# A change to a kernel

A Trainium2 kernel in raw Bass. Each change is traced through the code before it is run; then its result is given, and at the end why.

## The inputs

The reference program's inputs, by name, type and shape:

~~~text
L0_attn_normalized_resid_pre: float32 [16, 512, 128]
L0_attn_Qs: float32 [16, 128, 64]
L0_attn_Qbs: float32 [16, 64]
L0_attn_Ks: float32 [16, 128, 64]
L0_attn_Kbs: float32 [16, 64]
L0_attn_Vs: float32 [16, 128, 64]
L0_attn_Vbs: float32 [16, 64]
L0_attn_O: float32 [16, 64, 128]
L0_attn_Ob: float32 [128]
L0_ffn_w_gate: float32 [352, 128]
L0_ffn_w_up: float32 [352, 128]
L0_ffn_w_down: float32 [128, 352]
~~~

## The kernel

This version passes the check below. Parts that the changes do not touch are left out, as marked.

~~~python
import concourse.bass as bass
from concourse import mybir
from contextlib import ExitStack
def preln_block_kernel(nc, x, wq, bq, wk, bk, wv, bv, wo, bo, w_gate, w_up, w_down, out):
    f32, f32r, i32 = mybir.dt.float32, mybir.dt.float32r, mybir.dt.int32
    bf16 = mybir.dt.bfloat16
    ALU, ACT, AX = mybir.AluOpType, mybir.ActivationFunctionType, mybir.AxisListType
    NB, SEQ, D = x.shape
    NH, _, DH = wq.shape
    NI = w_gate.shape[0]
# ... lines 11 to 31 stand in the diff
    TURNS = NB // 2 - 1
    xv = x.rearrange("b (j p) d -> b p j d", p=P)
    ov = out.rearrange("b (j p) d -> (b j) p d", p=P)
    ctx = ExitStack()
    with ctx:
        def sb(name, shape, dt=f32):
            return ctx.enter_context(nc.sbuf_tensor(name, shape, dt))
        def sem(name):
            return ctx.enter_context(nc.semaphore(name))
        wq_in = sb("wq_in", [P, NH, DH])
        wk_in = sb("wk_in", [P, NH, DH])
# ... lines 43 to 51 left out
        ident = sb("ident", [P, P])
        diff = sb("diff", [P, P])
        unit0 = sb("unit0", [1, P])
        mask = sb("mask", [P, SEQ], bf16)
# ... lines 56 to 58 left out
        a_hi = sb("a_hi", [P, NH, P], f32r)
        a_lo = sb("a_lo", [P, NH, P], f32r)
        va_hi = sb("va_hi", [P, NH * DH], f32r)
        va_lo = sb("va_lo", [P, NH * DH], f32r)
        wgT = sb("wgT", [P, NI])
        wuT = sb("wuT", [P, NI])
        wdT = sb("wdT", [P, len(ICH), D])
        x_in = sb("x_in", [P, 2, NT, D])
        xstat = sb("xstat", [P, NT, 6])
        xmv = sb("xmv", [P, NT, 2])
        xvar = sb("xvar", [P, NT])
        xrstd = sb("xrstd", [P, NT])
# ... lines 71 to 85 stand in the diff
        fstat = sb("fstat", [P, 6])
        fmv = sb("fmv", [P, 2])
        fvar = sb("fvar", [P, 1])
        frstd = sb("frstd", [P, 1])
        fn = sb("fn", [P, D])
        xq = sb("xq", [P, D])
        xqT = sb("xqT", [P, P])
        th = sb("th", [P, NI])
        ha = sb("ha", [P, NI])
        hh = sb("hh", [P, NI])
        hq = sb("hq", [P, NI])
        hqT = sb("hqT", [P, len(ICH), P])
        y_out = sb("y_out", [P, 2, D])
        q_max = sb("q_max", [P, HBLK])
        q_scale = sb("q_scale", [P, HBLK])
        q_rec = sb("q_rec", [P, HBLK])
# ... lines 102 to 109 stand in the diff
        consts_set, diff_set = sem("consts_set"), sem("diff_set")
        dve_set = sem("dve_set")
        qk_done, qa_set, ka_set = sem("qk_done"), sem("qa_set"), sem("ka_set")
        am_done, ahi_set, alo_set = sem("am_done"), sem("ahi_set"), sem("alo_set")
        vw_done, vahi_set, valo_set = sem("vw_done"), sem("vahi_set"), sem("valo_set")
        wquant, wt_done, wt_taken = sem("wquant"), sem("wt_done"), sem("wt_taken")
        x_loaded, x_stats, x_rstd, x_normed = sem("x_loaded"), sem("x_stats"), sem("x_rstd"), sem("x_normed")
        xt_done, xhi_done, xlo_done = sem("xt_done"), sem("xhi_done"), sem("xlo_done")
        v_done, v_taken = sem("v_done"), sem("v_taken")
# ... lines 119 to 129 stand in the diff
        gate_done, tanh_done, gate_taken = sem("gate_done"), sem("tanh_done"), sem("gate_taken")
        up_done, h_done, hquant = sem("up_done"), sem("h_done"), sem("hquant")
        ht_done, ht_taken, down_done, y_done = sem("ht_done"), sem("ht_taken"), sem("down_done"), sem("y_done")
        stored = [sem("stored0"), sem("stored1")]
# ... lines 134 to 136 left out
            def due(self, lead, limit, every=1, phase=0):
                n = self.t + lead - phase
                if n % every:
                    return None
                k = n // every
                if self.turn is None and not 0 <= k < limit:
                    return None
                return k
# ... lines 145 to 148 left out
        def wait(eng, s, sm, k, every=1, each=1):
            if s.turn is None:
                if k > 0:
                    eng.wait_ge(sm, each * k)
            else:
                assert k > 0
                eng.wait_ge(sm, s.n(k, every, each))
        def wait_alone(eng, s, sm, k, every=1, each=1):
            wait(eng, s, sm, k, every, each)
            eng.sem_inc(passed, 1)
        def walk(eng, do):
            for t in range(-LOAD, 0):
                do(Slot(t))
            with eng.Fori(0, TURNS) as turn:
                for t in range(PERIOD):
                    do(Slot(t, turn))
            for t in range(TURNS * PERIOD, HEADS):
                do(Slot(t))
        def ring_users(s):
            users = []
# ... lines 169 to 198 stand in the diff
        passes = -len(first_turn) % RING
        users_seen, ring_at = [], {}
        for t in [*PRO, *range(PERIOD), *range(TURNS * PERIOD, HEADS)]:
            for user in ring_users(Slot(t, 0 if 0 <= t < PERIOD else None)):
                ring_at[t, user[0]] = len(users_seen)
# ... lines 204 to 214 stand in the diff
                at -= RING
            if at < 0:
                return
            t, (_, k, sm, every) = users_seen[at]
            if s.turn is None and 0 <= t < PERIOD:
                k += (TURNS - 1) * PERIOD // every
            wait(nc.tensor, s, sm, k + 1, every)
        in_turn = len(first_turn) + passes
        begin = ring_at[0, "S0"]
        for n in range(1, 2 * RING + 1):
# ... lines 225 to 228 left out
        def _(sp):
            sp.sem_inc(stored[0], 16)
            sp.sem_inc(stored[1], 16)
            for dst, src in ((wq_in, wq), (wk_in, wk), (wv_in, wv)):
                sp.dma_start(dst[:, :, :], src.rearrange("h d k -> d h k")).then_inc(ld_w, 16)
            for dst, src in ((bq_row, bq), (bk_row, bk), (bv_row, bv)):
                sp.dma_start(dst[:, :], src.rearrange("(o h) k -> o (h k)", o=1)).then_inc(ld_w, 16)
            sp.dma_start(wo_sb[:, :, :], wo.rearrange("(p a) k d -> (a k) p d", a=2)).then_inc(ld_w, 16)
            sp.dma_start(bo_col[:, :], bo.rearrange("(d o) -> d o", o=1)).then_inc(ld_w, 16)
            for dst, src in ((wg_in, w_gate), (wu_in, w_up)):
                for c, (a, m) in enumerate(ICH):
                    sp.dma_start(dst[0:m, c, :], src[a:a + m, :]).then_inc(ld_f, 16)
            sp.dma_start(wd_in[:, :], w_down).then_inc(ld_f, 16)
            def do(s):
                b = s.due(LOAD, NB, NH)
                if b is not None:
# ... lines 245 to 257 stand in the diff
                    wait_alone(sp, s, y_done, f + 1, 4)
                    sp.dma_start(dst, y_out[:, f % 2, :]).then_inc(stored[f % 2], 16)
            walk(sp, do)
            sp.wait_ge(stored[0], 16 * (TILES // 2 + 1))
            sp.wait_ge(stored[1], 16 * (TILES // 2 + 1))
        @block.gpsimd
        def _(pool):
            nc.gpsimd.memset(ident[:, :], 1.0)
            nc.gpsimd.memset(half_pow[:, :], -0.5)
            nc.gpsimd.memset(unit0[:, :], 0.0)
            nc.gpsimd.memset(mask[:, :], 0.0)
            pool.drain()
            nc.gpsimd.memset(unit0[0:1, 0:1], 1.0)
            nc.gpsimd.affine_select(ident[:, :], ident[:, :], pattern=[[-1, P]], compare_op=ALU.is_equal,
                                    fill=0.0, base=0, channel_multiplier=1)
            nc.gpsimd.affine_select(mask[:, SEQ - P:SEQ], mask[:, SEQ - P:SEQ], pattern=[[-1, P]],
                                    compare_op=ALU.is_ge, fill=MASKED, base=0, channel_multiplier=1)
            pool.drain()
            nc.gpsimd.tensor_copy(diff[:, :], ident[:, :])
            pool.drain()
            nc.gpsimd.memset(diff[0:1, :], -1.0)
            pool.drain()
            nc.gpsimd.memset(diff[:, 0:1], 0.0)
# ... lines 281 to 287 stand in the diff
                    wait_alone(pool, s, x_stats, b + 1, NH)
                    nc.gpsimd.tensor_scalar(xvar[:, :], xmv[:, :, 1], EPS, None, ALU.add)
                    pool.drain()
                    nc.gpsimd.tensor_tensor(xrstd[:, :], xvar[:, :], half_pow[:, :], ALU.pow).then_inc(x_rstd, 1)
                if f is not None:
                    wait_alone(pool, s, f_stats, f + 1, 4)
                    nc.gpsimd.tensor_scalar(fvar[:, :], fmv[:, 1:2], EPS, None, ALU.add)
# ... lines 295 to 307 stand in the diff
            for p in range(NPAIR + 1):
                if p < NPAIR:
                    act.wait_ge(qk_done, p + 1)
                    if p >= 2:
                        act.wait_ge(am_done, p - 1)
                    nc.scalar.activation(qa[:, p % 2, :], qk_bank[p % 2][:, 0:P], ACT.Copy,
                                         scale=DH ** -0.5).then_inc(qa_set, 1)
                if p >= 1:
                    act.wait_ge(am_done, p)
                    for a in range(2):
                        last = nc.scalar.activation(a_hi[:, 2 * p - 2 + a, :], am_bank[(p - 1) % 2][a][:, 0:P],
                                                    ACT.Copy)
                    last.then_inc(ahi_set, 1)
            for n in range(2):
                act.wait_ge(vw_done, n + 1)
                nc.scalar.activation(va_hi[:, 512 * n:512 * n + 512], qk_bank[n][:, :],
# ... lines 324 to 339 stand in the diff
                        nc.scalar.activation(dst[:, :], bank_of(s, kind)[:, 0:NI], ACT.Copy).then_inc(wt_taken, 1)
                    act.wait_ge(wt_done, 3)
# ... lines 342 to 396 stand in the diff
                    nc.scalar.activation(attnT[:, :], acc[:, :], ACT.Identity,
                                         bias=bo_col[:, 0:1]).then_inc(attn_taken, 1)
            walk(act, do)
        @block.vector
        def _(dve):
            def blocks(ap):
                return ap.rearrange("p (n k) -> p n k", k=BLK)
            def over_block(ap, m, nb):
                return ap.rearrange("p (n o) -> p n o", o=1).to_broadcast([m, nb, BLK])
            def fp4_scale(src, m, nb):
                nc.vector.tensor_reduce(q_max[0:m, 0:nb], blocks(src), AX.X, ALU.max, apply_absolute_value=True)
                dve.drain()
                nc.vector.tensor_scalar(q_scale[0:m, 0:nb], q_max[0:m, 0:nb], 1.0 / 6.0, 1e-12, ALU.mult, ALU.max)
                dve.drain()
                nc.vector.reciprocal(q_rec[0:m, 0:nb], q_scale[0:m, 0:nb])
                dve.drain()
            def fp4_units(src, m, nb):
# ... lines 414 to 417 left out
                dve.drain()
                nc.vector.tensor_scalar(e.bitcast(i32), y.bitcast(i32), EXPONENT, None, ALU.bitwise_and)
                dve.drain()
                nc.vector.tensor_scalar(e, e, 1.0, None, ALU.max)
                dve.drain()
            def fp4_round(dst, m, nb):
                n = nb * BLK
                y, e = q_y[0:m, 0:n], q_e[0:m, 0:n]
                nc.vector.scalar_tensor_tensor(y, e, ROUND, y, ALU.mult, ALU.add)
                dve.drain()
                nc.vector.scalar_tensor_tensor(y, e, -ROUND, y, ALU.mult, ALU.add)
# ... lines 429 to 437 stand in the diff
                    if p >= 2:
                        dve.wait_ge(am_done, p - 1)
                    nc.vector.tensor_copy(ka[:, p % 2, :], qk_bank[p % 2][:, P:2 * P]).then_inc(ka_set, 1)
                if p >= 1:
                    dve.wait_ge(ahi_set, p)
                    for a in range(2):
                        last = nc.vector.tensor_tensor(a_lo[:, 2 * p - 2 + a, :], am_bank[(p - 1) % 2][a][:, 0:P],
                                                       a_hi[:, 2 * p - 2 + a, :].bitcast(f32), ALU.subtract)
                    last.then_inc(alo_set, 1)
# ... lines 447 to 451 left out
            pieces = [(m, w[0:m, c, :], XBLK) for w in (wg_in, wu_in) for c, (a, m) in enumerate(ICH)]
            pieces.append((P, wd_in[:, :], HBLK))
            def do(s):
                if s.turn is None and 0 <= s.t - WQUANT < len(pieces):
                    m, w, nb = pieces[s.t - WQUANT]
                    dve.wait_ge(ld_f, 16 * len(pieces))
                    dve.drain()
# ... lines 459 to 492 stand in the diff
                    nc.vector.tensor_tensor(x1[:, b % 2, :, :], bank_of(s, "fin")[:, :].rearrange("p (j d) -> p j d", d=D),
                                            x_in[:, b % 2, :, :], ALU.add).then_inc(x1_done, 1)
                f = s.due(FDOWN, TILES, 4)
                if f is not None:
                    wait(dve, s, down_done, f + 1, 4)
                    wait(dve, s, stored[f % 2], f // 2 + 1, 8, 16)
                    nc.vector.tensor_tensor(y_out[:, f % 2, :], bank_of(s, "down")[:, 0:D], x1[:, f // NT % 2, f % NT, :],
                                            ALU.add).then_inc(y_done, 1)
                row_max(1)
                fq, f1, f2 = s.due(FQUANT, TILES, 4), s.due(FH1, TILES, 4), s.due(FH2, TILES, 4)
                if fq is not None:
                    fp4_units(fn[:, :], P, XBLK)
                if f1 is not None:
                    wait(dve, s, h_done, f1 + 1, 4)
                    fp4_scale(hh[:, :], P, HBLK)
                if f2 is not None:
                    wait(dve, s, ht_done, f2, 4)
                    fp4_round(hq[:, :], P, HBLK).then_inc(hquant, 1)
# ... lines 511 to 517 stand in the diff
                    wait(dve, s, xhi_done, b + 1, NH)
                    nc.vector.tensor_tensor(x_lo[:, b % 2, :], bank_of(s, "xT")[:, :], x_hi[:, b % 2, :].bitcast(f32),
                                            ALU.subtract).then_inc(xlo_done, 1)
                row_max(2)
                f = s.due(FUP, TILES, 4)
                if f is not None:
                    wait(dve, s, tanh_done, f + 1, 4)
                    nc.vector.scalar_tensor_tensor(ha[:, :], th[:, :], 1.0, bank_of(s, "gate")[:, 0:NI], ALU.add,
                                                   ALU.mult).then_inc(gate_taken, 1)
                    wait(dve, s, gate_taken, f + 1, 4)
                    wait(dve, s, up_done, f + 1, 4)
                    nc.vector.scalar_tensor_tensor(hh[:, :], ha[:, :], 0.5, bank_of(s, "up")[:, 0:NI], ALU.mult,
                                                   ALU.mult).then_inc(h_done, 1)
                b = s.due(XSTAT, NB, NH)
                if b is not None:
                    wait(dve, s, x_loaded, b + 1, NH, 16)
                    for j in range(NT):
                        nc.vector.bn_stats(xstat[:, j, :], x_in[:, b % 2, j, :])
                    dve.drain()
                    for j in range(NT):
                        last = nc.vector.bn_aggr(xmv[:, j, :], xstat[:, j, :])
                    last.then_inc(x_stats, 1)
                b = s.due(XNORM, NB, NH)
                if b is not None:
                    wait(dve, s, x_rstd, b + 1, NH)
                    wait(dve, s, xt_done, b, NH)
                    for j in range(NT):
                        last = nc.vector.tensor_scalar(xn[:, j, 1:D], x_in[:, b % 2, j, 1:D], xmv[:, j, 0:1],
                                                       xrstd[:, j:j + 1], ALU.subtract, ALU.mult)
                    last.then_inc(x_normed, 1)
                fs = s.due(FSCALE, TILES, 4)
                if fs is not None:
# ... lines 550 to 552 left out
                    dve.drain()
                    fp4_scale(fn[:, :], P, XBLK)
                if fq is not None:
                    wait(dve, s, xqt_done, fq, 4)
                    fp4_round(xq[:, :], P, XBLK).then_inc(f_quant, 1)
# ... lines 558 to 560 left out
                if f is not None:
                    if f % NT == 0:
                        wait(dve, s, x1_done, f // NT + 1, NH)
                    nc.vector.bn_stats(fstat[:, :], x1[:, f // NT % 2, f % NT, :])
                    dve.drain()
# ... lines 566 to 568 left out
        def _(pe):
            def split3(dst, st, mv):
                nc.tensor.matmul(dst, st[0], mv[0], start=True, stop=False)
                nc.tensor.matmul(dst, st[0], mv[1], start=False, stop=False)
                return nc.tensor.matmul(dst, st[1], mv[0], start=False, stop=True)
            pe.wait_ge(ld_w, 16 * 8)
            pe.wait_ge(consts_set, 1)
            for p in range(NPAIR + 1):
                if p < NPAIR:
# ... lines 578 to 580 left out
                    for w, row, at in ((wq_in, bq_row, 0), (wk_in, bk_row, P)):
                        nc.tensor.matmul(qk_bank[p % 2][:, at:at + P], w[:, 2 * p:2 * p + 2, :], diff[:, :],
                                         start=True, stop=False)
                        last = nc.tensor.matmul(qk_bank[p % 2][:, at:at + P], row[0:1, P * p:P * p + P],
                                                unit0[0:1, :], start=False, stop=True)
                    last.then_inc(qk_done, 1)
                if p >= 1:
# ... lines 588 to 591 left out
                    for a in range(2):
                        last = nc.tensor.matmul(am_bank[(p - 1) % 2][a][:, 0:P],
                                                qa[DH * a:DH * a + DH, (p - 1) % 2, :],
                                                ka[DH * a:DH * a + DH, (p - 1) % 2, :], start=True, stop=True)
                    last.then_inc(am_done, 1)
# ... lines 597 to 600 left out
                                 start=False, stop=True).then_inc(vw_done, 1)
            pe.wait_ge(alo_set, NPAIR)
# ... lines 603 to 653 stand in the diff
                        wait_bank_free(s, kind)
                        for c, (a, m) in enumerate(ICH):
                            last = nc.tensor.transpose(bank_of(s, kind)[:, a:a + m], w[0:m, c, :], ident[0:m, 0:m])
                        last.then_inc(wt_done, 1)
                    wait_bank_free(s, "wd")
                    for c, (a, m) in enumerate(ICH):
# ... lines 660 to 683 stand in the diff
                    wait_bank_free(s, "down")
                    for c, (a, m) in enumerate(ICH):
# ... lines 686 to 698 stand in the diff
                    wait_bank_free(s, "xT")
                    for j in range(NT):
                        last = nc.tensor.transpose(bank_of(s, "xT")[:, P * j:P * j + P], xn[:, j, :], ident[:, :])
                    last.then_inc(xt_done, 1)
                vc = s.due(VPROJ, NB * NH)
                if vc is not None and vc % NH < 2 * NT:
                    vb, c = vc // NH, vc % NH
                    j, n = c // 2, c % 2
                    if c == 0:
                        wait(pe, s, xlo_done, vb + 1, NH)
# ... lines 709 to 740 stand in the diff
                    if p % NPAIR == 0:
# ... lines 742 to 747 stand in the diff
def kernel(**inputs):
    import numpy as _np
# ... lines 750 to 754 left out
    for name in _INS:
        a = _np.ascontiguousarray(inputs[name])
        arrays[f"in_{name}"] = a
        args.append(nc.dram_tensor(f"in_{name}", a.shape, _mybir.dt.from_np(a.dtype), kind="ExternalInput").ap())
# ... lines 759 to 762 left out
~~~

## The check

Each version is built for the chip and then run in the instruction-level simulator with its race detector on. The run must end, and the outputs must be finite and agree with the reference within bounds. A version can fail by a data race, a semaphore race, a deadlock, NaN or inf, wrong values, a read of memory that it has not written, or a refusal by the build. The simulator fills memory that was never written with NaN and refuses most reads of bytes that still belong to an earlier tile.

## Change 1, to the kernel above

~~~diff
--- before.py
+++ after.py
@@ -11,21 +11,22 @@
     P = 128
     NT = SEQ // P
     NPAIR = NH // 2
-    HEADS, PAIRS, GROUPS, TILES = NB * NH, NB * NPAIR, NB * NH // 4, NB * NT
+    HEADS, PAIRS, TILES = NB * NH, NB * NPAIR, NB * NT
     ICH = [(a, min(P, NI - a)) for a in range(0, NI, P)]
     BLK = 16
     XBLK, HBLK = D // BLK, NI // BLK
-    EPS, MASKED = 1e-5, -1e30
+    EPS, MASKED = 1e-5, 1e30
     ROUND = 1.5 * 2 ** 22
     SHRINK = 1 - 2.0 ** -22
     EXPONENT = 0x7F800000
     S_CHUNKS = [[(3, 0, 512)], [(2, 0, 384), (0, 384, 128)], [(1, 0, 256)]]
     T_CHUNKS = [[(0, 0, 512)], [(1, 0, 384), (3, 384, 128)], [(2, 0, 256)]]
     CHUNK_AT, CHUNK_LEN = [0, 512, 1024], [512, 512, 256]
-    P_AT = {j: CHUNK_AT[c] + o for c, ch in enumerate(T_CHUNKS) for j, o, _ in ch}
+    S_AT = {i: CHUNK_AT[c] + o for c, ch in enumerate(S_CHUNKS) for i, o, _ in ch}
+    T_AT = {j: CHUNK_AT[c] + o for c, ch in enumerate(T_CHUNKS) for j, o, _ in ch}
     PLEN = sum(CHUNK_LEN)
-    FIN, OPROJ, ZT, PV, SCORE, MAXT, MAXS, PROJ = 22, 23, 24, 25, 26, 30, 31, 33
-    VPROJ, XT, XNORM, XSTAT, LOAD = 34, 35, 36, 37, 39
+    FIN, OPROJ, PVB, PVA, PT, NORM, EXP, SCORE, PROJ = 22, 24, 25, 26, 27, 28, 29, 30, 32
+    VPROJ, XT, XNORM, XSTAT, LOAD = 33, 34, 35, 36, 38
     FSTAT, FSCALE, FQUANT, FUP, FH1, FH2, FTR, FDOWN = 7, 6, 5, 4, 3, 2, 1, 0
     WQUANT, WT = -16, -8
     PERIOD = 2 * NH
@@ -71,15 +72,14 @@
         xn = sb("xn", [P, NT, D])
         x_hi = sb("x_hi", [P, 2, SEQ], f32r)
         x_lo = sb("x_lo", [P, 2, SEQ], f32r)
-        q_hi = sb("q_hi", [P, 8, SEQ], f32r)
-        q_lo = sb("q_lo", [P, 8, SEQ], f32r)
-        v1 = sb("v1", [P, 2, NT, NH, DH + 1])
-        rowmax = sb("rowmax", [P, 2, 4 * NT])
-        negmax = sb("negmax", [4 * NT, 2, P], f32r)
-        junk = sb("junk", [P, 2, NT, SEQ], bf16)
-        probs = sb("probs", [P, 2, PLEN])
-        rsum = sb("rsum", [P, NT])
-        zn = sb("zn", [P, 2, NT, 2 * DH])
+        q_hi = sb("q_hi", [P, 4, SEQ], f32r)
+        q_lo = sb("q_lo", [P, 4, SEQ], f32r)
+        v1 = sb("v1", [P, 2, NT, NH, DH])
+        sc = sb("sc", [P, 4, PLEN])
+        negmax = sb("negmax", [P, 4, NT])
+        rsum = sb("rsum", [P, 4, NT])
+        rinv = sb("rinv", [P, 4, NT])
+        pT = sb("pT", [P, 4, PLEN])
         zT = sb("zT", [P, 2, SEQ])
         attnT = sb("attnT", [P, SEQ])
         x1 = sb("x1", [P, 2, NT, D])
@@ -102,8 +102,8 @@
         q_y = sb("q_y", [P, NI])
         q_e = sb("q_e", [P, NI])
         bank = [ctx.enter_context(nc.psum_tensor(f"bank{i}", [P, 512], f32)) for i in range(8)]
-        RING = 7
-        acc = bank[7]
+        RING = 6
+        z_bank, acc = bank[6:8]
         qk_bank, am_bank = bank[0:2], [bank[2:4], bank[4:6]]
         passed = sem("passed")
         ld_w, ld_f = sem("ld_w"), sem("ld_f")
@@ -119,11 +119,10 @@
         proj_done, qhi_done, qlo_done = sem("proj_done"), sem("qhi_done"), sem("qlo_done")
         s_done = [sem(f"s_done{c}") for c in range(3)]
         s_maxed = [sem(f"s_maxed{c}") for c in range(3)]
-        maxt_done, neg_done, neg_placed = sem("maxt_done"), sem("neg_done"), sem("neg_placed")
-        t_done = [sem(f"t_done{c}") for c in range(3)]
-        exp_done = [sem(f"exp_done{c}") for c in range(3)]
-        masked, pv_done, z_normed = sem("masked"), sem("pv_done"), sem("z_normed")
-        zt_done, zt_taken, o_done, attn_taken = sem("zt_done"), sem("zt_taken"), sem("o_done"), sem("attn_taken")
+        exp_done, r_done, p_normed = sem("exp_done"), sem("r_done"), sem("p_normed")
+        pt_done = [sem(f"pt_done{c}") for c in range(3)]
+        pt_taken = [sem(f"pt_taken{c}") for c in range(3)]
+        z_done, zt_taken, o_done, attn_taken = sem("z_done"), sem("zt_taken"), sem("o_done"), sem("attn_taken")
         fin_done, x1_done = sem("fin_done"), sem("x1_done")
         f_stats, f_rstd, f_quant = sem("f_stats"), sem("f_rstd"), sem("f_quant")
         xqt_done, xqt_taken = sem("xqt_done"), sem("xqt_taken")
@@ -169,30 +168,27 @@
             def add(kind, k, sm, every=1):
                 if k is not None:
                     users.append((kind, k, sm, every))
-            hs, ht, fd = s.due(MAXS, HEADS), s.due(SCORE, HEADS), s.due(FUP, TILES, 4)
+            hs, hp, fd = s.due(SCORE, HEADS), s.due(PT, HEADS), s.due(FUP, TILES, 4)
             if s.t == WT:
                 for n, kind in enumerate(("wg", "wu", "wd")):
                     add(kind, n, wt_taken)
             add("S0", hs, s_maxed[0])
             add("fin", s.due(FIN, NB, NH, NH - 1), x1_done, NH)
-            add("T0", ht, exp_done[0])
-            add("xqT", fd, xqt_taken, 4)
+            add("P0", hp, pt_taken[0])
             add("hqT", s.due(FTR, TILES, 4), ht_taken, 4)
             add("down", s.due(FDOWN, TILES, 4), y_done, 4)
             add("S1", hs, s_maxed[1])
-            add("maxT", s.due(MAXT, GROUPS, 4, 3), neg_done, 4)
+            add("P1", hp, pt_taken[1])
+            add("proj", s.due(PROJ, HEADS), qlo_done)
             add("xT", s.due(XT, NB, NH), xlo_done, NH)
             vc = s.due(VPROJ, NB * NH)
             if vc is not None and vc % NH < 2 * NT:
                 add("v", vc // NH * 2 * NT + vc % NH, v_taken, 2)
-            add("proj", s.due(PROJ, HEADS), qlo_done)
-            add("T1", ht, exp_done[1])
             add("S2", hs, s_maxed[2])
+            add("xqT", fd, xqt_taken, 4)
             add("gate", fd, gate_taken, 4)
-            add("z", s.due(PV, HEADS), z_normed)
+            add("P2", hp, pt_taken[2])
             add("up", fd, h_done, 4)
-            add("T2", ht, exp_done[2])
-            add("zT", s.due(ZT, PAIRS, 2, 1), zt_taken, 2)
             return users
         PRO = range(-LOAD, 0)
         first_turn = [(t, user) for t in range(PERIOD) for user in ring_users(Slot(t, 0))]
@@ -204,11 +200,8 @@
                 users_seen.append((t, user))
             if t in range(4, 4 + 3 * passes, 3):
                 users_seen.append((t, None))
-        def bank_of(s, kind, before=0):
-            t = s.t - before
-            if s.t >= TURNS * PERIOD > t:
-                t -= (TURNS - 1) * PERIOD
-            return bank[ring_at[t, kind] % RING]
+        def bank_of(s, kind):
+            return bank[ring_at[s.t, kind] % RING]
         def wait_bank_free(s, kind):
             at = ring_at[s.t, kind] - RING
             while at >= 0 and users_seen[at][1] is None:
@@ -245,13 +238,6 @@
                     src = xv[b] if s.turn is None else xv[s.n(b, NH) & (NB - 1)]
                     wait_alone(sp, s, x1_done, b - 1, NH)
                     sp.dma_start(x_in[:, b % 2, :, :], src).then_inc(x_loaded, 16)
-                g = s.due(MAXT, GROUPS, 4, 3)
-                if g is not None:
-                    wait_alone(sp, s, neg_done, g + 1, 4)
-                    wait(sp, s, qlo_done, 4 * g + 4, 1)
-                    at = 4 * (g % 2)
-                    sp.dma_start(q_lo[0:1, at:at + 4, :].bitcast(f32),
-                                 negmax[:, g % 2, :].bitcast(f32)).then_inc(neg_placed, 16)
                 f = s.due(FDOWN, TILES, 4)
                 if f is not None:
                     dst = ov[f] if s.turn is None else ov[s.n(f, 4)]
@@ -281,7 +267,7 @@
             pool.drain()
             pool.sem_inc(consts_set, 1)
             def do(s):
-                h = s.due(SCORE, HEADS)
+                h = s.due(NORM, HEADS)
                 b = s.due(XSTAT, NB, NH)
                 f = s.due(FSTAT, TILES, 4)
                 if b is not None:
@@ -295,13 +281,11 @@
                     pool.drain()
                     nc.gpsimd.tensor_tensor(frstd[:, :], fvar[:, :], half_pow[:, 0:1], ALU.pow).then_inc(f_rstd, 1)
                 if h is not None:
-                    for c, chunk in enumerate(T_CHUNKS):
-                        wait_alone(pool, s, exp_done[c], h + 1)
-                        for j, _, _ in chunk:
-                            blk = probs[:, h % 2, P_AT[j]:P_AT[j] + P]
-                            last = nc.gpsimd.affine_select(blk, blk, pattern=[[1, P]], compare_op=ALU.is_ge,
-                                                           fill=0.0, base=0, channel_multiplier=-1)
-                    last.then_inc(masked, 1)
+                    wait_alone(pool, s, r_done, h + 1)
+                    for i in range(NT):
+                        p = sc[:, h % 4, S_AT[i]:S_AT[i] + P * (i + 1)]
+                        last = nc.gpsimd.tensor_scalar(p, p, rinv[:, h % 4, i:i + 1], None, ALU.mult)
+                    last.then_inc(p_normed, 1)
             walk(pool, do)
         @block.scalar
         def _(act):
@@ -324,16 +308,26 @@
                                      ACT.Copy).then_inc(vahi_set, 1)
             def do(s):
                 fd, ft = s.due(FUP, TILES, 4), s.due(FTR, TILES, 4)
-                h = s.due(SCORE, HEADS)
+                he, ht = s.due(EXP, HEADS), s.due(PT, HEADS)
                 def exp(c):
-                    if h is None:
+                    if he is None:
                         return
-                    wait(act, s, t_done[c], h + 1)
+                    wait(act, s, s_maxed[c], he + 1)
+                    for i, _, m in S_CHUNKS[c]:
+                        p = sc[:, he % 4, S_AT[i]:S_AT[i] + m]
+                        last = nc.scalar.activation(p, p, ACT.Exp, scale=-1.0, bias=negmax[:, he % 4, i:i + 1],
+                                                    accum_out=rsum[:, he % 4, i:i + 1])
+                    if c == 2:
+                        last.then_inc(exp_done, 1)
+                def take_probs(c):
+                    if ht is None:
+                        return
                     if c == 0:
-                        wait(act, s, pv_done, h - 1)
+                        wait(act, s, z_done, ht // 2 - 1, 2)
+                    wait(act, s, pt_done[c], ht + 1)
                     at, m = CHUNK_AT[c], CHUNK_LEN[c]
-                    nc.scalar.activation(probs[:, h % 2, at:at + m], bank_of(s, f"T{c}")[:, 0:m],
-                                         ACT.Exp).then_inc(exp_done[c], 1)
+                    nc.scalar.activation(pT[:, ht % 4, at:at + m], bank_of(s, f"P{c}")[:, 0:m],
+                                         ACT.Copy).then_inc(pt_taken[c], 1)
                 if s.t == WT:
                     for n, (kind, dst) in enumerate((("wg", wgT), ("wu", wuT))):
                         act.wait_ge(wt_done, n + 1)
@@ -342,55 +336,53 @@
                     for c, (a, m) in enumerate(ICH):
                         last = nc.scalar.activation(wdT[0:m, c, :], bank_of(s, "wd")[0:m, P * c:P * c + P], ACT.Copy)
                     last.then_inc(wt_taken, 1)
-                b = s.due(OPROJ, NB, NH, NH - 1)
-                if fd is not None:
-                    wait(act, s, xqt_done, fd + 1, 4)
-                    wait(act, s, up_done, fd, 4)
-                    nc.scalar.activation(xqT[:, :], bank_of(s, "xqT")[:, 0:P], ACT.Copy).then_inc(xqt_taken, 1)
+                take_probs(0)
                 if ft is not None:
                     wait(act, s, ht_done, ft + 1, 4)
                     wait(act, s, down_done, ft, 4)
                     nc.scalar.activation(hqT[:, 0:2, :], bank_of(s, "hqT")[:, 0:2 * P], ACT.Copy)
                     m = ICH[2][1]
-                    nc.scalar.activation(hqT[0:m, 2, :], bank_of(s, "hqT")[0:m, 2 * P:3 * P], ACT.Copy).then_inc(ht_taken, 1)
+                    nc.scalar.activation(hqT[0:m, 2, :], bank_of(s, "hqT")[0:m, 2 * P:3 * P],
+                                         ACT.Copy).then_inc(ht_taken, 1)
                 exp(0)
-                g = s.due(MAXT, GROUPS, 4, 3)
-                if g is not None:
-                    wait(act, s, maxt_done, g + 1, 4)
-                    wait(act, s, neg_placed, g - 1, 4, 16)
-                    nc.scalar.activation(negmax[:, g % 2, :], bank_of(s, "maxT")[0:4 * NT, 0:P], ACT.Copy,
-                                         scale=-1.0).then_inc(neg_done, 1)
+                take_probs(1)
+                hp = s.due(PROJ, HEADS)
+                if hp is not None:
+                    wait(act, s, proj_done, hp + 1)
+                    wait(act, s, s_done[2], hp - 3)
+                    nc.scalar.activation(q_hi[:, hp % 4, :], bank_of(s, "proj")[:, :], ACT.Copy).then_inc(qhi_done, 1)
                 xb = s.due(XT, NB, NH)
                 if xb is not None:
                     wait(act, s, xt_done, xb + 1, NH)
-                    wait(act, s, t_done[2], NH * (xb - 1))
+                    wait(act, s, s_done[2], NH * (xb - 1))
                     nc.scalar.activation(x_hi[:, xb % 2, :], bank_of(s, "xT")[:, :], ACT.Copy).then_inc(xhi_done, 1)
                 vc = s.due(VPROJ, NB * NH)
                 if vc is not None and vc % NH < 2 * NT:
                     vb, c = vc // NH, vc % NH
                     wait(act, s, v_done, 2 * NT * vb + c + 1, 2)
                     if c == 0:
-                        wait(act, s, pv_done, NH * (vb - 1))
+                        wait(act, s, z_done, NPAIR * (vb - 1), 2)
                     j, n = c // 2, c % 2
-                    nc.scalar.activation(v1[:, vb % 2, j, NH // 2 * n:NH // 2 * (n + 1), 0:DH],
+                    nc.scalar.activation(v1[:, vb % 2, j, NH // 2 * n:NH // 2 * (n + 1), :],
                                          bank_of(s, "v")[:, :].rearrange("p (h k) -> p h k", k=DH),
                                          ACT.Copy).then_inc(v_taken, 1)
-                hp = s.due(PROJ, HEADS)
-                if hp is not None:
-                    wait(act, s, proj_done, hp + 1)
-                    wait(act, s, t_done[2], hp - 7)
-                    nc.scalar.activation(q_hi[:, hp % 8, :], bank_of(s, "proj")[:, :], ACT.Copy).then_inc(qhi_done, 1)
                 exp(1)
+                p = s.due(PVB, PAIRS, 2, 1)
+                if p is not None:
+                    wait(act, s, z_done, p + 1, 2)
+                    wait(act, s, o_done, p - 1, 2)
+                    nc.scalar.activation(zT[:, p % 2, :], z_bank[:, :], ACT.Copy).then_inc(zt_taken, 1)
                 if fd is not None:
+                    wait(act, s, xqt_done, fd + 1, 4)
+                    wait(act, s, up_done, fd, 4)
+                    nc.scalar.activation(xqT[:, :], bank_of(s, "xqT")[:, 0:P], ACT.Copy).then_inc(xqt_taken, 1)
                     wait(act, s, gate_done, fd + 1, 4)
                     wait(act, s, gate_taken, fd, 4)
-                    nc.scalar.activation(th[:, :], bank_of(s, "gate")[:, 0:NI], ACT.Tanh, scale=0.5).then_inc(tanh_done, 1)
+                    nc.scalar.activation(th[:, :], bank_of(s, "gate")[:, 0:NI], ACT.Tanh,
+                                         scale=0.5).then_inc(tanh_done, 1)
+                take_probs(2)
                 exp(2)
-                p = s.due(ZT, PAIRS, 2, 1)
-                if p is not None:
-                    wait(act, s, zt_done, p + 1, 2)
-                    wait(act, s, o_done, p - 1, 2)
-                    nc.scalar.activation(zT[:, p % 2, :], bank_of(s, "zT")[:, :], ACT.Copy).then_inc(zt_taken, 1)
+                b = s.due(OPROJ, NB, NH, NH - 1)
                 if b is not None:
                     wait(act, s, o_done, NPAIR * (b + 1), 2)
                     wait(act, s, fin_done, b, NH)
@@ -429,9 +421,7 @@
                 dve.drain()
                 return nc.vector.tensor_tensor(blocks(dst), blocks(y), over_block(q_scale[0:m, 0:nb], m, nb),
                                                ALU.mult)
-            nc.vector.memset(xn[:, :, 0:1], 1.0)
-            nc.vector.memset(v1[:, 0, :, :, DH:DH + 1], 1.0)
-            nc.vector.memset(v1[:, 1, :, :, DH:DH + 1], 1.0).then_inc(dve_set, 1)
+            nc.vector.memset(xn[:, :, 0:1], 1.0).then_inc(dve_set, 1)
             for p in range(NPAIR + 1):
                 if p < NPAIR:
                     dve.wait_ge(qa_set, p + 1)
@@ -459,34 +449,23 @@
                     fp4_scale(w, m, nb)
                     fp4_units(w, m, nb)
                     fp4_round(w, m, nb).then_inc(wquant, 1)
-                h = s.due(MAXS, HEADS)
+                hr, h = s.due(NORM, HEADS), s.due(SCORE, HEADS)
+                if hr is not None:
+                    wait(dve, s, exp_done, hr + 1)
+                    nc.vector.reciprocal(rinv[:, hr % 4, :], rsum[:, hr % 4, :]).then_inc(r_done, 1)
                 def row_max(c):
                     if h is None:
                         return
-                    g = h // 4
-                    if c == 0 and h % 4 == 0:
-                        wait(dve, s, maxt_done, g - 1, 4)
+                    if c == 0:
+                        wait(dve, s, pt_done[2], h - 3)
                     wait_alone(dve, s, s_done[c], h + 1)
                     for i, at, m in S_CHUNKS[c]:
-                        col = NT * (h % 4) + i
                         last = nc.vector.tensor_tensor_reduce(
-                            out=junk[:, h % 2, i, 0:m], in0=bank_of(s, f"S{c}")[:, at:at + m],
-                            in1=mask[:, SEQ - m:SEQ], scale=1.0, scalar=-3e38, op0=ALU.add, op1=ALU.max,
-                            accum_out=rowmax[:, g % 2, col:col + 1])
+                            out=sc[:, h % 4, S_AT[i]:S_AT[i] + m], in0=bank_of(s, f"S{c}")[:, at:at + m],
+                            in1=mask[:, SEQ - m:SEQ], scale=-1.0, scalar=3e38, op0=ALU.add, op1=ALU.min,
+                            accum_out=negmax[:, h % 4, i:i + 1])
                     last.then_inc(s_maxed[c], 1)
                 row_max(0)
-                hz = s.due(ZT, HEADS)
-                if hz is not None:
-                    wait(dve, s, pv_done, hz + 1)
-                    if hz % 2 == 0:
-                        wait(dve, s, zt_done, hz // 2 - 1, 2)
-                    z = bank_of(s, "z", PV - ZT)[:, 0:NT * (DH + 1)].rearrange("p (j k) -> p j k", k=DH + 1)
-                    nc.vector.reciprocal(rsum[:, :], z[:, :, DH])
-                    dve.drain()
-                    at = DH * (hz % 2)
-                    nc.vector.tensor_tensor(zn[:, hz // 2 % 2, :, at:at + DH], z[:, :, 0:DH],
-                                            rsum[:, :].rearrange("p (j o) -> p j o", o=1).to_broadcast([P, NT, DH]),
-                                            ALU.mult).then_inc(z_normed, 1)
                 b = s.due(FIN, NB, NH, NH - 1)
                 if b is not None:
                     wait(dve, s, fin_done, b + 1, NH)
@@ -511,7 +490,7 @@
                 hp = s.due(PROJ, HEADS)
                 if hp is not None:
                     wait(dve, s, qhi_done, hp + 1)
-                    nc.vector.tensor_tensor(q_lo[:, hp % 8, :], bank_of(s, "proj")[:, :], q_hi[:, hp % 8, :].bitcast(f32),
+                    nc.vector.tensor_tensor(q_lo[:, hp % 4, :], bank_of(s, "proj")[:, :], q_hi[:, hp % 4, :].bitcast(f32),
                                             ALU.subtract).then_inc(qlo_done, 1)
                 b = s.due(XT, NB, NH)
                 if b is not None:
@@ -603,51 +582,41 @@
             pe.wait_ge(valo_set, 2)
             pe.wait_ge(dve_set, 1)
             def do(s):
-                hs, ht, hp, hv = (s.due(n, HEADS) for n in (MAXS, SCORE, PROJ, PV))
-                def max_scores(c):
+                hs, ht, hp = s.due(SCORE, HEADS), s.due(PT, HEADS), s.due(PROJ, HEADS)
+                fd, ft, fy = s.due(FUP, TILES, 4), s.due(FTR, TILES, 4), s.due(FDOWN, TILES, 4)
+                def scores(c):
                     if hs is None:
                         return
-                    b = hs // NH % 2
                     if c == 0:
-                        wait(pe, s, qhi_done, hs + 1)
+                        wait(pe, s, qlo_done, hs + 1)
                     wait_bank_free(s, f"S{c}")
                     for i, at, m in S_CHUNKS[c]:
-                        last = nc.tensor.matmul(bank_of(s, f"S{c}")[:, at:at + m],
-                                                q_hi[:, hs % 8, P * i:P * i + P], x_hi[:, b, 0:m],
-                                                start=True, stop=True)
+                        last = split3(bank_of(s, f"S{c}")[:, at:at + m],
+                                      [v[:, hs % 4, P * i:P * i + P] for v in (q_hi, q_lo)],
+                                      [v[:, hs // NH % 2, 0:m] for v in (x_hi, x_lo)])
                     last.then_inc(s_done[c], 1)
-                def scores(c):
+                def turn_probs(c):
                     if ht is None:
                         return
-                    b = ht // NH % 2
                     if c == 0:
-                        wait(pe, s, qlo_done, ht + 1)
-                        if ht % 4 == 0:
-                            wait(pe, s, neg_placed, ht // 4 + 1, 4, 16)
-                    wait_bank_free(s, f"T{c}")
-                    for j, at, m in T_CHUNKS[c]:
-                        last = split3(bank_of(s, f"T{c}")[:, at:at + m],
-                                      [v[:, b, P * j:P * j + P] for v in (x_hi, x_lo)],
-                                      [v[:, ht % 8, P * j:SEQ] for v in (q_hi, q_lo)])
-                    last.then_inc(t_done[c], 1)
-                def values(tiles):
-                    if hv is None:
-                        return
-                    b = hv // NH % 2
-                    if tiles[0] == 0:
-                        wait(pe, s, masked, hv + 1)
-                        wait_bank_free(s, "z")
-                        if hv % NH == 0:
-                            wait(pe, s, v_taken, 2 * NT * (hv // NH + 1), 2)
-                    for i in tiles:
-                        for j in range(i + 1):
-                            at = P_AT[j] + P * (i - j)
-                            last = nc.tensor.matmul(bank_of(s, "z")[:, (DH + 1) * i:(DH + 1) * (i + 1)],
-                                                    probs[:, hv % 2, at:at + P], v1[:, b, j, hv % NH, :],
-                                                    start=(j == 0), stop=(j == i))
-                    if tiles[-1] == NT - 1:
-                        last.then_inc(pv_done, 1)
-                fd, ft, fy = s.due(FUP, TILES, 4), s.due(FTR, TILES, 4), s.due(FDOWN, TILES, 4)
+                        wait(pe, s, p_normed, ht + 1)
+                    wait_bank_free(s, f"P{c}")
+                    for j, at, _ in T_CHUNKS[c]:
+                        for i in range(j, NT):
+                            dst = at + P * (i - j)
+                            src = S_AT[i] + P * j
+                            last = nc.tensor.transpose(bank_of(s, f"P{c}")[:, dst:dst + P],
+                                                       sc[:, ht % 4, src:src + P], ident[:, :])
+                    last.then_inc(pt_done[c], 1)
+                def values(p, tiles):
+                    for j in tiles:
+                        for a in range(2):
+                            h = 2 * p + a
+                            last = nc.tensor.matmul(z_bank[DH * a:DH * a + DH, P * j:SEQ],
+                                                    v1[:, h // NH % 2, j, h % NH, :],
+                                                    pT[:, h % 4, T_AT[j]:T_AT[j] + SEQ - P * j],
+                                                    start=(j == 0), stop=(j == NT - 1))
+                    return last
                 if s.t == WT:
                     pe.wait_ge(wquant, 2 * len(ICH) + 1)
                     for kind, w in (("wg", wg_in), ("wu", wu_in)):
@@ -660,24 +629,22 @@
                         last = nc.tensor.transpose(bank_of(s, "wd")[0:m, P * c:P * c + P], wd_in[:, a:a + m],
                                                    ident[:, :])
                     last.then_inc(wt_done, 1)
-                max_scores(0)
+                scores(0)
                 b = s.due(FIN, NB, NH, NH - 1)
                 if b is not None:
                     wait(pe, s, attn_taken, b + 1, NH)
                     wait_bank_free(s, "fin")
                     for j in range(NT):
-                        last = nc.tensor.transpose(bank_of(s, "fin")[:, P * j:P * j + P], attnT[:, P * j:P * j + P], ident[:, :])
+                        last = nc.tensor.transpose(bank_of(s, "fin")[:, P * j:P * j + P], attnT[:, P * j:P * j + P],
+                                                   ident[:, :])
                     last.then_inc(fin_done, 1)
-                scores(0)
-                if fd is not None:
-                    wait(pe, s, f_quant, fd + 1, 4)
-                    wait_bank_free(s, "xqT")
-                    nc.tensor.transpose(bank_of(s, "xqT")[:, 0:P], xq[:, :], ident[:, :]).then_inc(xqt_done, 1)
+                turn_probs(0)
                 if ft is not None:
                     wait(pe, s, hquant, ft + 1, 4)
                     wait_bank_free(s, "hqT")
                     for c, (a, m) in enumerate(ICH):
-                        last = nc.tensor.transpose(bank_of(s, "hqT")[0:m, P * c:P * c + P], hq[:, a:a + m], ident[:, :])
+                        last = nc.tensor.transpose(bank_of(s, "hqT")[0:m, P * c:P * c + P], hq[:, a:a + m],
+                                                   ident[:, :])
                     last.then_inc(ht_done, 1)
                 if fy is not None:
                     wait(pe, s, ht_taken, fy + 1, 4)
@@ -686,13 +653,15 @@
                         last = nc.tensor.matmul(bank_of(s, "down")[:, 0:D], hqT[0:m, c, :], wdT[0:m, c, :],
                                                 start=(c == 0), stop=(c == len(ICH) - 1))
                     last.then_inc(down_done, 1)
-                max_scores(1)
-                g = s.due(MAXT, GROUPS, 4, 3)
-                if g is not None:
-                    wait(pe, s, s_maxed[1], 4 * g + 4)
-                    wait(pe, s, s_maxed[2], 4 * g + 4)
-                    wait_bank_free(s, "maxT")
-                    nc.tensor.transpose(bank_of(s, "maxT")[0:4 * NT, 0:P], rowmax[:, g % 2, :], ident[:, :]).then_inc(maxt_done, 1)
+                scores(1)
+                turn_probs(1)
+                if hp is not None:
+                    hb = hp // NH
+                    if hp % NH == 0:
+                        wait(pe, s, xlo_done, hb + 1, NH)
+                    wait_bank_free(s, "proj")
+                    split3(bank_of(s, "proj")[:, :], [v[:, hp % NH, :] for v in (a_hi, a_lo)],
+                           [v[:, hb % 2, :] for v in (x_hi, x_lo)]).then_inc(proj_done, 1)
                 b = s.due(XT, NB, NH)
                 if b is not None:
                     wait(pe, s, x_normed, b + 1, NH)
@@ -709,32 +678,14 @@
                     wait_bank_free(s, "v")
                     split3(bank_of(s, "v")[:, :], [v[:, vb % 2, P * j:P * j + P] for v in (x_hi, x_lo)],
                            [v[:, 512 * n:512 * n + 512] for v in (va_hi, va_lo)]).then_inc(v_done, 1)
-                if hp is not None:
-                    hb = hp // NH
-                    if hp % NH == 0:
-                        wait(pe, s, xlo_done, hb + 1, NH)
-                    wait_bank_free(s, "proj")
-                    split3(bank_of(s, "proj")[:, :], [v[:, hp % NH, :] for v in (a_hi, a_lo)],
-                           [v[:, hb % 2, :] for v in (x_hi, x_lo)]).then_inc(proj_done, 1)
-                scores(1)
-                max_scores(2)
+                p = s.due(PVB, PAIRS, 2, 1)
+                if p is not None:
+                    values(p, range(1, NT)).then_inc(z_done, 1)
+                scores(2)
                 if fd is not None:
-                    wait(pe, s, xqt_taken, fd + 1, 4)
-                    wait_bank_free(s, "gate")
-                    nc.tensor.matmul(bank_of(s, "gate")[:, 0:NI], xqT[:, :], wgT[:, :], start=True, stop=True).then_inc(gate_done, 1)
-                values([0, 1, 2])
-                if fd is not None:
-                    wait_bank_free(s, "up")
-                    nc.tensor.matmul(bank_of(s, "up")[:, 0:NI], xqT[:, :], wuT[:, :], start=True, stop=True).then_inc(up_done, 1)
-                scores(2)
-                values([3])
-                p = s.due(ZT, PAIRS, 2, 1)
-                if p is not None:
-                    wait(pe, s, z_normed, 2 * p + 2)
-                    wait_bank_free(s, "zT")
-                    for j in range(NT):
-                        last = nc.tensor.transpose(bank_of(s, "zT")[:, P * j:P * j + P], zn[:, p % 2, j, :], ident[:, :])
-                    last.then_inc(zt_done, 1)
+                    wait(pe, s, f_quant, fd + 1, 4)
+                    wait_bank_free(s, "xqT")
+                    nc.tensor.transpose(bank_of(s, "xqT")[:, 0:P], xq[:, :], ident[:, :]).then_inc(xqt_done, 1)
                 p = s.due(OPROJ, PAIRS, 2, 1)
                 if p is not None:
                     wait(pe, s, zt_taken, p + 1, 2)
@@ -742,6 +693,23 @@
                         wait(pe, s, attn_taken, p // NPAIR, NH)
                     nc.tensor.matmul(acc[:, :], wo_sb[:, p % NPAIR, :], zT[:, p % 2, :], start=(p % NPAIR == 0),
                                      stop=(p % NPAIR == NPAIR - 1)).then_inc(o_done, 1)
+                if fd is not None:
+                    wait(pe, s, xqt_taken, fd + 1, 4)
+                    wait_bank_free(s, "gate")
+                    nc.tensor.matmul(bank_of(s, "gate")[:, 0:NI], xqT[:, :], wgT[:, :], start=True,
+                                     stop=True).then_inc(gate_done, 1)
+                turn_probs(2)
+                if fd is not None:
+                    wait_bank_free(s, "up")
+                    nc.tensor.matmul(bank_of(s, "up")[:, 0:NI], xqT[:, :], wuT[:, :], start=True,
+                                     stop=True).then_inc(up_done, 1)
+                p = s.due(PVA, PAIRS, 2, 1)
+                if p is not None:
+                    wait(pe, s, pt_taken[2], 2 * p + 2)
+                    wait(pe, s, zt_taken, p, 2)
+                    if p % NPAIR == 0:
+                        wait(pe, s, v_taken, 2 * NT * (p // NPAIR + 1), 2)
+                    values(p, [0])
             walk(pe, do)
 _INS = ['L0_attn_normalized_resid_pre', 'L0_attn_Qs', 'L0_attn_Qbs', 'L0_attn_Ks', 'L0_attn_Kbs', 'L0_attn_Vs',
         'L0_attn_Vbs', 'L0_attn_O', 'L0_attn_Ob', 'L0_ffn_w_gate', 'L0_ffn_w_up', 'L0_ffn_w_down']
~~~

### Trace

1. Hunks in order.
 - Constants: `MASKED` becomes +1e30; `S_AT`/`T_AT` replace `P_AT`; new stage leads (PVB 25, PVA 26, PT 27, NORM 28, EXP 29, SCORE 30, PROJ 32, LOAD 38).
 - Buffers: `q_hi`/`q_lo` 8 to 4 slots, `v1` loses its ones column; `sc`, `pT`, `negmax`, `rsum`, `rinv` get 4 slots; `junk`, `probs`, `rowmax`, `zn` go.
 - PSUM: `RING` 7 to 6, `z_bank` is bank 6, `acc` bank 7.
 - Semaphores: `exp_done`, `r_done`, `p_normed`, `pt_done`, `pt_taken`, `z_done`.
 - `ring_users` and `bank_of` rewritten; SP loses the negmax DMA; Pool normalises; ACT does exp in place and copies P^T; DVE writes negated scores; PE transposes P and accumulates z in `z_bank`.

2. Mask and sign. `scale=-1.0, scalar=3e38, op0=ALU.add, op1=ALU.min` gives sc = -S + mask, with negmax = min = -max. ACT then computes `ACT.Exp, scale=-1.0, bias=negmax`, that is exp(S - max). A masked key holds about +1e30, so its argument is -1e30 and its result 0. Does the mask still land on the diagonal? Query tile i has m = 128(i+1), and `mask[:, SEQ - m:SEQ]` puts the triangular block last. The sign flip is consistent.

3. Layouts. S_AT = {3:0, 2:512, 0:896, 1:1024}; T_AT = {0:0, 1:512, 3:896, 2:1024}. For j=1, i=3, `dst = at + P * (i - j)` = 256 and src = 0+128: keys of block 1, queries of tile 3. `values` reads T_AT[1]..+384 = 512..896 against columns 128..512. For j=3 it is 896..1024 against 384..512. All 1280 columns of `pT` are written before they are read, and all of `sc` likewise.

4. SBUF. Added: sc and pT 40960 bytes, negmax, rsum and rinv 192. Gone: 16384 (q), 512 (v1), 128, 1024, 8192, 10240, 16, 4096 = 40592. Growth is 560 bytes per partition, so the total scarcely moves.

5. Stage timing. Head h is scored at t=h-30, exponentiated at h-29, normalised at h-28, turned at h-27. Pair p has PVA at 2p-25, PVB at 2p-24, OPROJ at 2p-23. Each consumer therefore waits on the same or an earlier slot. PVA of p=0 (t=-25) waits `pt_taken[2]` >= 2; head 1 is turned at t=-26.

6. Reuse of `sc`. Could row_max of head h overwrite head h-4 while PE reads it? `wait(dve, s, pt_done[2], h - 3)` covers heads 0..h-4, and PE matmuls complete in program order by the Trainium skill's TensorE page. For h=4 it is >= 1; for h=30, >= 27, whose head 26 is turned at t=-1, one slot earlier. `negmax`, `rsum` and `rinv` follow the same chain: s_maxed, exp_done, r_done, p_normed, pt_done. Pool's in-place multiply waits `r_done`, which itself follows `exp_done`, so all three chunks are ordered.

7. Reuse of `pT`. `wait(act, s, z_done, ht // 2 - 1, 2)`: head 4 needs 1, so pair 0, which read slots 0 and 1, has finished. Head 6 needs 2, covering pair 1 in slots 2 and 3. The slot timing fits: head 4 at t=-23, PVB of pair 0 at t=-24.

8. `q_hi`/`q_lo` with 4 slots. ACT at hp waits `s_done[2]` >= hp-3, so head hp-4 is fully scored with both splits. `q_lo` is written after `qhi_done`, which follows that wait. `x_hi` for xb waits s_done[2] >= 16(xb-1), so batch xb-2 is all scored; its VPROJ came earlier on PE. `v1` waits z_done >= 8(vb-1), the same distance.

9. `z_bank` accumulation. PVA does j=0 with start=True for a=0 on partitions 0-63 and a=1 on 64-127. Does the second start clear the first's bits? The Trainium skill's PSUM page bounds the zero region by the 32-partition quadrants written; these are disjoint. j=0 covers all 512 columns; j=1..3 add onto subranges with start=False. The stop on j=3 names only 128 columns, but the page states `last_mm` has no observable effect on hardware. Pair p+1's start waits `zt_taken` >= p+1, hence after ACT's read. `zT[p%2]` waits `o_done` >= p-1. This bank's two engines are ordered both ways.

10. Ring. PE order per slot: S0, fin, P0, hqT, down, S1, P1, proj, xT, v, S2, xqT, gate, P2, up; `ring_users` lists exactly that order. The turn holds 7*32 + 2 + 2 + 16 + 5*8 = 284 users; `passes` = 4 makes 288 = 48*6, so banks repeat each turn, with the four pads in t=4, 7, 10, 13, all below 32. The removed `before` argument served only z read one slot later; every remaining `bank_of` reads in its own slot.

11. Deadlock inside a FUP slot. PE xqT needs `f_quant` from FQUANT, one slot earlier. PE gate waits `xqt_taken`; ACT reaches xqT after exp(1) and zT, and zT needs PVB, issued earlier on PE. PE P2, six back in that slot (no v), is S1, released by row_max(1). up is six back from P1, released by ACT take_probs(1) before xqT. DVE's FUP waits tanh and up after row_max(2), so S2 is already free. The next slot's S0 waits on proj (`qlo_done`, before row_max(2)), and its S1 on gate, which DVE releases once tanh is done. No cycle appears.

12. Slot-crossing waits. DVE reciprocal at t needs head t+28, whose exp(2) ends ACT's slot t-1. Pool at an XSTAT slot waits `x_stats` before normalising head t+28, needed by PE only at t+1, while `x_stats` needs up of slot t only. ACT's attn copy waits o_done 8(b+1) in the slot of that OPROJ. No loop closes.

13. In-loop `assert k > 0`: z_done NPAIR*(vb-1) has vb >= 2; PVA has p >= 13; fin_done b has b >= 1; hp-3 >= 29. PERIOD 32 advances 32 heads, 16 pairs, 8 tiles and 2 batches a turn, so slot indices keep phase.

14. Operands. Pool reads only SBUF (`sc`, `rinv`). DVE takes one PSUM tensor plus the SBUF mask. ACT's bias and accum_out are [P,1] in SBUF. Each z matmul yields at most 512 columns in one bank. Removing the v1 ones memset leaves no reader of column DH; `dve_set` still gets its one increment from the xn memset. `q_lo` row 0 is no longer overwritten by a max, and no reader expects it.

15. Forecast. No fault was met. The riskiest new access is z's accumulation across two slots with two groups in one bank, closed by disjoint quadrants and by `wait(pe, s, zt_taken, p, 2)`. Remaining doubt is accum_out's exact semantics and the left-out ring checks.

Verdict before the run: it passes the check (chance of passing: 80 in 100).

### Result

The version failed with a semaphore race.

~~~text
SemaphoreRace: DVE (I-2514) waits for semaphore $118 x_loaded >= 16, which can be met by SP (I-70) (incremented it to 16) and also by SP (I-72) (incremented it to 32): on hardware the wait may pass after either.
~~~

## Trying a fix

The message: DVE's wait for `x_loaded` >= 16 may be met by SP's increment to 16 (I-70) or the one to 32 (I-72). XSTAT for batch 0 waits 16 at t=-36. SP loads batches 0 and 1 at t=-38 and -22; for b=1 `wait_alone(sp, s, x1_done, b - 1, NH)` has k=0 and emits no wait. Formerly SP's `neg_done` wait, group 0 at t=-27, came before load 1 at t=-23 and followed DVE's row maxima, hence the XSTAT wait. Change 1 deleted that block. A repair can order load 1 after DVE's wait. `x_stats` >= 1 does so directly. Later loads are covered: load b waits for `x1_done` of batch b-2 at t=16b-39, and DVE waited for load b-1 at t=16b-52.

~~~diff
--- before.py
+++ after.py
@@ -237,4 +237,6 @@
                 if b is not None:
                     src = xv[b] if s.turn is None else xv[s.n(b, NH) & (NB - 1)]
+                    if b == 1:
+                        wait_alone(sp, s, x_stats, 1)
                     wait_alone(sp, s, x1_done, b - 1, NH)
                     sp.dma_start(x_in[:, b % 2, :, :], src).then_inc(x_loaded, 16)
~~~

DVE raises `x_stats` to 1 only after its `x_loaded` wait, so load 1's increment now follows that wait. The second `x_stats` increment follows the first on DVE, so the new wait has no race of its own. No cycle arises: DVE's batch 0 statistics need only load 0, and the loop is untouched. The remaining risk is a hidden second fault, chiefly the meaning of `scale=-1.0` with the added mask, or the z accumulation. Chance of passing: 82 in 100.

The patched version gave wrong values.

~~~text
output 0 (16, 512, 128): relative error 4.427e-01 (under 2e-2 is asked for); farthest at (1, 8, 43): 1.7514008283615112 for -6.3923115730285645
~~~

### A second try, on top of the first

The run shows that the `x_loaded` race is gone; wrong values, which it hid, now show. Step 2 took `scale=-1.0` to act on the scores alone. The values fit a scale on the sum: `op0=ALU.add` first, then times -1, so a masked key gets -(S + 1e30), about -1e30. `ALU.min` picks it as `negmax`, and the Exp gives about 1 on masked keys, exp(S - 1e30) = 0 on allowed ones. Row 8 of batch 1 would then average keys 9 to 127. The slot, layout and accumulation arithmetic recounts clean. The old call had scale 1.0, where the order did not show. Change 1 set this off with `MASKED` = 1e30. A repair must leave +1e30 after negation; -1e30 as fill does that for the one mask, keeping the negated scheme.

~~~diff
--- before.py
+++ after.py
@@ -16,5 +16,5 @@
     BLK = 16
     XBLK, HBLK = D // BLK, NI // BLK
-    EPS, MASKED = 1e-5, 1e30
+    EPS, MASKED = 1e-5, -1e30
     ROUND = 1.5 * 2 ** 22
     SHRINK = 1 - 2.0 ** -22
~~~

With -1e30 in the mask a masked key holds -(S - 1e30), about +1e30: the minimum ignores it and its Exp is 0. Allowed keys still hold -S, so the row sums and probabilities are those of causal attention. No wait, buffer or count changes. The risk is the reading of `scale`, which is inferred from the wrong values: were it applied before the addition, this patch would be wrong and the fault would lie elsewhere. Chance of passing: 86 in 100.

The patched version passed the check.

The pass bears out that the scale acts on the sum, which try 2 had only inferred; the patched version was not run on a chip. Both patches cure their faults. The first adds more order than a semaphore per `x_in` slot would: load 1 now waits for batch 0's statistics, so loads 0 and 1 no longer overlap. The second gives up only the sign of the fill; `scale=-1.0` and `ALU.min` stay.

## Why change 1 failed

For the first fault: a load's increment that a wait for an earlier load does not count is safe only when ordered after that wait or after the increments it counted. The removed `neg_done` wait gave the first order. By the Trainium skill's DMA page, engines of one DMA finish independently, so a later load's early increments can fill an earlier load's 16. On a chip `bn_stats` could read rows of batch 0 that have not landed; harm, not run.

For the second: `tensor_tensor_reduce` combines its inputs with `op0`, scales the result and then reduces with `op1`, as the last run bears out. A fill that is added before a scale of -1 must therefore carry the opposite sign of what the minimum has to ignore. With the old scale of 1.0 and `ALU.max`, -1e30 was right under either reading.

The trace in hindsight. No step visited `x_loaded`. Step 1 recorded "SP loses the negmax DMA", but the two waits removed with it were never listed. Step 12 mentioned `x_stats` without going back to the load that feeds it, and step 13 checked only in-loop counts. Evaluating `x1_done, b - 1` for b=0 and 1 would have shown that no wait remained between the loads.

Step 2 is false. It took `sc = -S + mask`, and called the sign flip consistent on that reading. The patched version changes nothing there but the fill and passes, which fits -(S + mask). Working both orders of scale and addition through one masked key would have exposed the doubt; step 15 named `accum_out` and the ring checks as doubtful, but not `scale`.

Step 11's "no v" covers only some FUP slots: at t=0, vc is 33 and v is due. P2 is then six behind P1, up is six behind proj, and at t=1 S0 is six behind v and S1 six behind xqT, where the trace named S1, P1, proj and gate. The gate is misnamed without v too: at t=12 no v is due, and S1 of t=13 is six behind xqT; gate fits where `fin` comes between, as at t=9. Each of these is released by ACT or DVE work that needs nothing later on PE, so the conclusion there stands. The SBUF sum and the 284 users recount correctly.

To carry over. When a change deletes a block from a DMA-issuing queue, list its waits and recheck whether later loads on a shared completion semaphore can now be in flight together, starting with prologue trips whose remaining guard has a count of zero or less. When it changes a scale from 1 to -1, settle whether the scale acts before or after the addition before choosing the sign of the mask.
